# Mixer/feed-forward phase: next block's recurrent-layer steps moved one hidden-tile slot later, and the previous block's output normalisation moved inside layer 1

A Trainium2 kernel in raw Bass, reviewed for correctness before it was run.

## The reference

~~~python
import numpy as np
import jax
import jax.numpy as jnp
def _softmax(x, axis=-1):
    return jax.nn.softmax(x, axis=axis)
def _gelu(x):
    return jax.nn.gelu(x, approximate=True)
def _silu(x):
    return jax.nn.silu(x)
def _sigmoid(x):
    return jax.nn.sigmoid(x)
def _layernorm(x, axis=-1, eps=1e-05):
    m = jnp.mean(x, axis=axis, keepdims=True)
    v = jnp.var(x, axis=axis, keepdims=True)
    return (x - m) / jnp.sqrt(v + eps)
def _scatter_add(tgt, idx, src, axis=0):
    return tgt.at[idx].add(src)
def _segment_sum(src, seg, n):
    return jax.ops.segment_sum(src, seg, n)
kernel_name = 'mk_sandwich_d2_jaxref_r4_0d09eb'
def setup_inputs(seed: int=0):
    np.random.seed(seed)
    _w = jnp.asarray
    def _L0_attn_setup():
        import jax, jax.numpy as jnp
        import numpy as np
        EPS = 1e-05
        key = jax.random.key(seed)
        ks = jax.random.split(key, 7)
        B, T, H = (4, 1024, 256)
        x = jax.random.normal(ks[0], (B, T, H), dtype=jnp.float32)
        gamma = jnp.ones((H,), dtype=jnp.float32)
        beta = jnp.zeros((H,), dtype=jnp.float32)
        s = 1.0 / np.sqrt(H)
        Wg = jax.random.uniform(ks[1], (H, H), minval=-s, maxval=s, dtype=jnp.float32)
        bg = jax.random.uniform(ks[2], (H,), minval=-s, maxval=s, dtype=jnp.float32)
        Wc = jax.random.uniform(ks[3], (H, H), minval=-s, maxval=s, dtype=jnp.float32)
        bc = jax.random.uniform(ks[4], (H,), minval=-s, maxval=s, dtype=jnp.float32)
        return {'x': x, 'gamma': gamma, 'beta': beta, 'Wg': Wg, 'bg': bg, 'Wc': Wc, 'bc': bc}
    _L0_attn_in = _L0_attn_setup()
    def _L0_ffn_setup():
        import jax, jax.numpy as jnp
        import numpy as np
        D_IN, D_HID = (256, 1024)
        def _ternary(key, shape):
            return jax.random.randint(key, shape, -1, 2).astype(jnp.float32)
        def _tlin(x, w, s):
            return jnp.einsum('bsi,oi->bso', x, w) * s
        key = jax.random.key(seed)
        ks = jax.random.split(key, 12)
        inv = lambda fan: 1.0 / np.sqrt(fan).astype(np.float32)
        return {'x': jax.random.normal(ks[0], (4, 512, D_IN), dtype=jnp.float32), 'w1_w': _ternary(ks[1], (D_HID, D_IN)), 'w1_s': jax.random.uniform(ks[2], (D_HID,), dtype=jnp.float32) * inv(D_IN), 'w2_w': _ternary(ks[3], (D_HID, D_IN)), 'w2_s': jax.random.uniform(ks[4], (D_HID,), dtype=jnp.float32) * inv(D_IN), 'h1_w': _ternary(ks[5], (D_HID, D_HID)), 'h1_s': jax.random.uniform(ks[6], (D_HID,), dtype=jnp.float32) * inv(D_HID), 'h2_w': _ternary(ks[7], (D_HID, D_HID)), 'h2_s': jax.random.uniform(ks[8], (D_HID,), dtype=jnp.float32) * inv(D_HID), 'w3_w': _ternary(ks[9], (D_IN, D_HID)), 'w3_s': jax.random.uniform(ks[10], (D_IN,), dtype=jnp.float32) * inv(D_HID)}
    _L0_ffn_in = _L0_ffn_setup()
    def _L1_attn_setup():
        import jax, jax.numpy as jnp
        import numpy as np
        B, T, C, I = (4, 1024, 256, 1024)
        def rmsnorm(x, w, eps=1e-06):
            return x * jax.lax.rsqrt(jnp.mean(x * x, axis=-1, keepdims=True) + eps) * w
        def shift(h):
            return jnp.pad(h, ((0, 0), (1, 0), (0, 0)))[:, :-1]
        def wkv_scan(k, v, w, u):
            ew = jnp.exp(jnp.clip(w, -20.0, 20.0))
            def step(carry, kv):
                a, b = carry
                kt, vt = kv
                ekt = jnp.exp(jnp.clip(u + kt, -20.0, 20.0))
                out = (a + ekt * vt) / (b + ekt + 1e-08)
                ek = jnp.exp(jnp.clip(kt, -20.0, 20.0))
                return ((ew * a + ek * vt, ew * b + ek), out)
            init = (jnp.zeros((k.shape[0], k.shape[2]), jnp.float32), jnp.zeros((k.shape[0], k.shape[2]), jnp.float32))
            _, out = jax.lax.scan(step, init, (k.swapaxes(0, 1), v.swapaxes(0, 1)))
            return out.swapaxes(0, 1)
        key = jax.random.key(seed)
        ks = jax.random.split(key, 16)
        s = 1.0 / np.sqrt(C)
        si = 1.0 / np.sqrt(I)
        return {'x': jax.random.normal(ks[0], (B, T, C), jnp.float32), 'ln1_w': jnp.ones((C,), jnp.float32), 'ln2_w': jnp.ones((C,), jnp.float32), 'time_decay': jax.random.normal(ks[1], (C,), jnp.float32) * 0.1 - 5.0, 'time_first': jax.random.normal(ks[2], (C,), jnp.float32) * 0.01, 'time_mix_k': jnp.full((C,), 0.5, jnp.float32), 'time_mix_v': jnp.full((C,), 0.5, jnp.float32), 'time_mix_r': jnp.full((C,), 0.5, jnp.float32), 'W_key': jax.random.normal(ks[3], (C, C), jnp.float32) * s, 'W_value': jax.random.normal(ks[4], (C, C), jnp.float32) * s, 'W_recept': jax.random.normal(ks[5], (C, C), jnp.float32) * s, 'W_out': jax.random.normal(ks[6], (C, C), jnp.float32) * s, 'time_mix_k2': jnp.full((C,), 0.5, jnp.float32), 'time_mix_r2': jnp.full((C,), 0.5, jnp.float32), 'W_key2': jax.random.normal(ks[7], (C, I), jnp.float32) * s, 'W_value2': jax.random.normal(ks[8], (I, C), jnp.float32) * si, 'W_recept2': jax.random.normal(ks[9], (C, C), jnp.float32) * s}
    _L1_attn_in = _L1_attn_setup()
    def _L1_ffn_setup():
        import jax, jax.numpy as jnp
        import numpy as np
        B, S, H, DFF, E, K = (2, 512, 256, 512, 8, 2)
        def _moe(x, Wg, W1, b1, W2, b2, W3, b3):
            Bm, Sm, Hm = x.shape
            xt = x.reshape(-1, Hm)
            gout = xt @ Wg.T
            topv, topi = jax.lax.top_k(gout, K)
            w = jax.nn.softmax(topv, axis=-1)
            comb = jnp.einsum('tke,tk->te', jax.nn.one_hot(topi, E, dtype=x.dtype), w)
            g = jnp.einsum('th,efh->etf', xt, W1) + b1[:, None, :]
            v = jnp.einsum('th,efh->etf', xt, W2) + b2[:, None, :]
            h = jax.nn.silu(g) * v
            eo = jnp.einsum('etf,ehf->eth', h, W3) + b3[:, None, :]
            out = jnp.einsum('eth,te->th', eo, comb)
            return out.reshape(Bm, Sm, Hm)
        key = jax.random.key(seed)
        ks = jax.random.split(key, 8)
        sc_h = 1.0 / np.sqrt(H)
        sc_f = 1.0 / np.sqrt(DFF)
        x = jax.random.normal(ks[0], (B, S, H), dtype=jnp.float32)
        Wg = jax.random.uniform(ks[1], (E, H), jnp.float32, -sc_h, sc_h)
        W1 = jax.random.uniform(ks[2], (E, DFF, H), jnp.float32, -sc_h, sc_h)
        b1 = jax.random.uniform(ks[3], (E, DFF), jnp.float32, -sc_h, sc_h)
        W2 = jax.random.uniform(ks[4], (E, DFF, H), jnp.float32, -sc_h, sc_h)
        b2 = jax.random.uniform(ks[5], (E, DFF), jnp.float32, -sc_h, sc_h)
        W3 = jax.random.uniform(ks[6], (E, H, DFF), jnp.float32, -sc_f, sc_f)
        b3 = jax.random.uniform(ks[7], (E, H), jnp.float32, -sc_f, sc_f)
        return {'x': x, 'Wg': Wg, 'W1': W1, 'b1': b1, 'W2': W2, 'b2': b2, 'W3': W3, 'b3': b3}
    _L1_ffn_in = _L1_ffn_setup()
    _d = {'L0_attn_x': _L0_attn_in['x'], 'L0_attn_gamma': _L0_attn_in['gamma'], 'L0_attn_beta': _L0_attn_in['beta'], 'L0_attn_Wg': _L0_attn_in['Wg'], 'L0_attn_bg': _L0_attn_in['bg'], 'L0_attn_Wc': _L0_attn_in['Wc'], 'L0_attn_bc': _L0_attn_in['bc'], 'L0_ffn_w1_w': _L0_ffn_in['w1_w'], 'L0_ffn_w1_s': _L0_ffn_in['w1_s'], 'L0_ffn_w2_w': _L0_ffn_in['w2_w'], 'L0_ffn_w2_s': _L0_ffn_in['w2_s'], 'L0_ffn_h1_w': _L0_ffn_in['h1_w'], 'L0_ffn_h1_s': _L0_ffn_in['h1_s'], 'L0_ffn_h2_w': _L0_ffn_in['h2_w'], 'L0_ffn_h2_s': _L0_ffn_in['h2_s'], 'L0_ffn_w3_w': _L0_ffn_in['w3_w'], 'L0_ffn_w3_s': _L0_ffn_in['w3_s'], 'L1_attn_ln1_w': _L1_attn_in['ln1_w'], 'L1_attn_ln2_w': _L1_attn_in['ln2_w'], 'L1_attn_time_decay': _L1_attn_in['time_decay'], 'L1_attn_time_first': _L1_attn_in['time_first'], 'L1_attn_time_mix_k': _L1_attn_in['time_mix_k'], 'L1_attn_time_mix_v': _L1_attn_in['time_mix_v'], 'L1_attn_time_mix_r': _L1_attn_in['time_mix_r'], 'L1_attn_W_key': _L1_attn_in['W_key'], 'L1_attn_W_value': _L1_attn_in['W_value'], 'L1_attn_W_recept': _L1_attn_in['W_recept'], 'L1_attn_W_out': _L1_attn_in['W_out'], 'L1_attn_time_mix_k2': _L1_attn_in['time_mix_k2'], 'L1_attn_time_mix_r2': _L1_attn_in['time_mix_r2'], 'L1_attn_W_key2': _L1_attn_in['W_key2'], 'L1_attn_W_value2': _L1_attn_in['W_value2'], 'L1_attn_W_recept2': _L1_attn_in['W_recept2'], 'L1_ffn_Wg': _L1_ffn_in['Wg'], 'L1_ffn_W1': _L1_ffn_in['W1'], 'L1_ffn_b1': _L1_ffn_in['b1'], 'L1_ffn_W2': _L1_ffn_in['W2'], 'L1_ffn_b2': _L1_ffn_in['b2'], 'L1_ffn_W3': _L1_ffn_in['W3'], 'L1_ffn_b3': _L1_ffn_in['b3']}
    _x0 = _d['L0_attn_x']
    _d['L0_attn_x'] = jax.random.normal(jax.random.fold_in(jax.random.key(seed), 1), (4, 1024, 256), dtype=_x0.dtype)
    del _x0
    return _d
def reference(L0_attn_x, L0_attn_gamma, L0_attn_beta, L0_attn_Wg, L0_attn_bg, L0_attn_Wc, L0_attn_bc, L0_ffn_w1_w, L0_ffn_w1_s, L0_ffn_w2_w, L0_ffn_w2_s, L0_ffn_h1_w, L0_ffn_h1_s, L0_ffn_h2_w, L0_ffn_h2_s, L0_ffn_w3_w, L0_ffn_w3_s, L1_attn_ln1_w, L1_attn_ln2_w, L1_attn_time_decay, L1_attn_time_first, L1_attn_time_mix_k, L1_attn_time_mix_v, L1_attn_time_mix_r, L1_attn_W_key, L1_attn_W_value, L1_attn_W_recept, L1_attn_W_out, L1_attn_time_mix_k2, L1_attn_time_mix_r2, L1_attn_W_key2, L1_attn_W_value2, L1_attn_W_recept2, L1_ffn_Wg, L1_ffn_W1, L1_ffn_b1, L1_ffn_W2, L1_ffn_b2, L1_ffn_W3, L1_ffn_b3):
    def _L0_attn_ref(x, gamma, beta, Wg, bg, Wc, bc):
        import jax, jax.numpy as jnp
        import numpy as np
        EPS = 1e-05
        mu = jnp.mean(x, axis=-1, keepdims=True)
        var = jnp.mean((x - mu) ** 2, axis=-1, keepdims=True)
        normed = (x - mu) * jax.lax.rsqrt(var + EPS) * gamma + beta
        z = jax.nn.sigmoid(jnp.einsum('bth,oh->bto', normed, Wg) + bg)
        c = jnp.einsum('bth,oh->bto', normed, Wc) + bc
        B, T, H = x.shape
        def step(h, zc):
            z_t, c_t = zc
            h = (1.0 - z_t) * h + z_t * c_t
            return (h, h)
        h0 = jnp.zeros((B, H), dtype=x.dtype)
        _, hs = jax.lax.scan(step, h0, (jnp.swapaxes(z, 0, 1), jnp.swapaxes(c, 0, 1)))
        return jnp.swapaxes(hs, 0, 1) + x
    def _L0_ffn_ref(x, w1_w, w1_s, w2_w, w2_s, h1_w, h1_s, h2_w, h2_s, w3_w, w3_s):
        import jax, jax.numpy as jnp
        import numpy as np
        D_IN, D_HID = (256, 1024)
        def _ternary(key, shape):
            return jax.random.randint(key, shape, -1, 2).astype(jnp.float32)
        def _tlin(x, w, s):
            return jnp.einsum('bsi,oi->bso', x, w) * s
        h = jax.nn.silu(_tlin(x, w1_w, w1_s)) * _tlin(x, w2_w, w2_s)
        h = jax.nn.gelu(_tlin(h, h1_w, h1_s), approximate=False)
        h = jax.nn.gelu(_tlin(h, h2_w, h2_s), approximate=False)
        return _tlin(h, w3_w, w3_s)
    def _L1_attn_ref(x, ln1_w, ln2_w, time_decay, time_first, time_mix_k, time_mix_v, time_mix_r, W_key, W_value, W_recept, W_out, time_mix_k2, time_mix_r2, W_key2, W_value2, W_recept2):
        import jax, jax.numpy as jnp
        import numpy as np
        B, T, C, I = (4, 1024, 256, 1024)
        def rmsnorm(x, w, eps=1e-06):
            return x * jax.lax.rsqrt(jnp.mean(x * x, axis=-1, keepdims=True) + eps) * w
        def shift(h):
            return jnp.pad(h, ((0, 0), (1, 0), (0, 0)))[:, :-1]
        def wkv_scan(k, v, w, u):
            ew = jnp.exp(jnp.clip(w, -20.0, 20.0))
            def step(carry, kv):
                a, b = carry
                kt, vt = kv
                ekt = jnp.exp(jnp.clip(u + kt, -20.0, 20.0))
                out = (a + ekt * vt) / (b + ekt + 1e-08)
                ek = jnp.exp(jnp.clip(kt, -20.0, 20.0))
                return ((ew * a + ek * vt, ew * b + ek), out)
            init = (jnp.zeros((k.shape[0], k.shape[2]), jnp.float32), jnp.zeros((k.shape[0], k.shape[2]), jnp.float32))
            _, out = jax.lax.scan(step, init, (k.swapaxes(0, 1), v.swapaxes(0, 1)))
            return out.swapaxes(0, 1)
        h = rmsnorm(x, ln1_w)
        sh = shift(h)
        xk = h * time_mix_k + sh * (1 - time_mix_k)
        xv = h * time_mix_v + sh * (1 - time_mix_v)
        xr = h * time_mix_r + sh * (1 - time_mix_r)
        k = xk @ W_key
        v = xv @ W_value
        r = jax.nn.sigmoid(xr @ W_recept)
        w = -jnp.exp(time_decay)
        u = time_first
        wkv = wkv_scan(k.astype(jnp.float32), v.astype(jnp.float32), w, u).astype(x.dtype)
        x = x + r * wkv @ W_out
        h = rmsnorm(x, ln2_w)
        sh = shift(h)
        xk = h * time_mix_k2 + sh * (1 - time_mix_k2)
        xr = h * time_mix_r2 + sh * (1 - time_mix_r2)
        k2 = jnp.square(jax.nn.relu(xk @ W_key2))
        r2 = jax.nn.sigmoid(xr @ W_recept2)
        return x + r2 * (k2 @ W_value2)
    def _L1_ffn_ref(x, Wg, W1, b1, W2, b2, W3, b3):
        import jax, jax.numpy as jnp
        import numpy as np
        B, S, H, DFF, E, K = (2, 512, 256, 512, 8, 2)
        def _moe(x, Wg, W1, b1, W2, b2, W3, b3):
            Bm, Sm, Hm = x.shape
            xt = x.reshape(-1, Hm)
            gout = xt @ Wg.T
            topv, topi = jax.lax.top_k(gout, K)
            w = jax.nn.softmax(topv, axis=-1)
            comb = jnp.einsum('tke,tk->te', jax.nn.one_hot(topi, E, dtype=x.dtype), w)
            g = jnp.einsum('th,efh->etf', xt, W1) + b1[:, None, :]
            v = jnp.einsum('th,efh->etf', xt, W2) + b2[:, None, :]
            h = jax.nn.silu(g) * v
            eo = jnp.einsum('etf,ehf->eth', h, W3) + b3[:, None, :]
            out = jnp.einsum('eth,te->th', eo, comb)
            return out.reshape(Bm, Sm, Hm)
        return _moe(x, Wg, W1, b1, W2, b2, W3, b3)
    x = L0_attn_x
    x = x + _layernorm(_L0_attn_ref(_layernorm(x, axis=-1), L0_attn_gamma, L0_attn_beta, L0_attn_Wg, L0_attn_bg, L0_attn_Wc, L0_attn_bc), axis=-1)
    x = x + _layernorm(_L0_ffn_ref(_layernorm(x, axis=-1), L0_ffn_w1_w, L0_ffn_w1_s, L0_ffn_w2_w, L0_ffn_w2_s, L0_ffn_h1_w, L0_ffn_h1_s, L0_ffn_h2_w, L0_ffn_h2_s, L0_ffn_w3_w, L0_ffn_w3_s), axis=-1)
    x = x + _layernorm(_L1_attn_ref(_layernorm(x, axis=-1), L1_attn_ln1_w, L1_attn_ln2_w, L1_attn_time_decay, L1_attn_time_first, L1_attn_time_mix_k, L1_attn_time_mix_v, L1_attn_time_mix_r, L1_attn_W_key, L1_attn_W_value, L1_attn_W_recept, L1_attn_W_out, L1_attn_time_mix_k2, L1_attn_time_mix_r2, L1_attn_W_key2, L1_attn_W_value2, L1_attn_W_recept2), axis=-1)
    x = x + _layernorm(_L1_ffn_ref(_layernorm(x, axis=-1), L1_ffn_Wg, L1_ffn_W1, L1_ffn_b1, L1_ffn_W2, L1_ffn_b2, L1_ffn_W3, L1_ffn_b3), axis=-1)
    return x
_drawn_inputs = setup_inputs
def setup_inputs(seed=0):
    import zlib
    import numpy as np
    out = dict(_drawn_inputs(seed))
    spreads = {'L0_attn_gamma': (1.0, 0.2),
     'L0_attn_beta': (0.0, 0.1),
     'L1_attn_ln1_w': (1.0, 0.6),
     'L1_attn_ln2_w': (1.0, 0.2),
     'L1_attn_time_mix_k': (0.5, 0.6),
     'L1_attn_time_mix_v': (0.5, 0.6),
     'L1_attn_time_mix_r': (0.5, 0.6),
     'L1_attn_time_mix_k2': (0.5, 0.2),
     'L1_attn_time_mix_r2': (0.5, 0.597)}
    factors = {'L0_attn_bg': 3.234,
     'L1_attn_time_decay': 5.582,
     'L1_attn_time_first': 200.0,
     'L1_ffn_b1': 2.902,
     'L1_ffn_b2': 2.905}
    for name, (base, spread) in spreads.items():
        noise = np.random.default_rng([zlib.crc32(name.encode()), seed]).standard_normal(out[name].shape)
        drawn = base * np.exp(spread * noise) if base else spread * noise
        out[name] = jnp.asarray(drawn.astype(out[name].dtype))
    for name, factor in factors.items():
        out[name] = (out[name] * factor).astype(out[name].dtype)
    return out
~~~

## The kernel before

This version passed the check below.

Parts that the change does not touch are left out, as marked.

~~~python
import concourse.bass as bass
from concourse import mybir
from contextlib import ExitStack
import numpy as np
fp32 = mybir.dt.float32
fp32r = mybir.dt.float32r
u32 = mybir.dt.uint32
i32 = mybir.dt.int32
bf16 = mybir.dt.bfloat16
ALU = mybir.AluOpType
ACT = mybir.ActivationFunctionType
AX = mybir.AxisListType
ADD, SUB, MUL, MAX, MIN = ALU.add, ALU.subtract, ALU.mult, ALU.max, ALU.min
P = 128
N_TOK = 4096
SEQ = 1024
D = 256
DC = D // P
HID = 1024
HC = HID // P
BLK = 512
TPB = BLK // P
NBLK = N_TOK // BLK
EXP = 8
FF = 512
FC = FF // P
REGION = N_TOK + P
N_TILES = 2 * N_TOK // P + EXP
ROW = D + 4
PARTS = 3
LN_EPS = 1e-5
RMS_EPS = 1e-6
CLIP = (float(np.exp(np.float32(-20.0))), float(np.exp(np.float32(20.0))))
VEC = {}
# ... lines 35 to 40 left out
N_VEC = _at
# ... lines 42 to 56 left out
def build(nc, x_in, vecs_in, w3s_in, wg_in, wc_in, w1_in, w2_in, h1_in, h2_in, w3_in,
# ... lines 58 to 60 left out
    with ctx:
# ... lines 62 to 73 left out
        def sem(name):
            phase_sems.append(nc.alloc_semaphore(name))
# ... lines 76 to 80 left out
        xs_mid = nc.dram_tensor("x_after_ffn", [N_TOK, D], fp32, kind="Internal").ap()
# ... lines 82 to 84 left out
        x3_dram = nc.dram_tensor("x_after_mixing", [N_TOK, D], fp32, kind="Internal").ap()
        x3_blocks = x3_dram.rearrange("(t p) d -> p t d", p=P)
        routed = nc.dram_tensor("routed_rows", [EXP * REGION + P, ROW], fp32, kind="Internal").ap()
        expert_out = nc.dram_tensor("expert_rows", [2 * N_TOK + N_TILES * P, D], fp32, kind="Internal").ap()
# ... lines 89 to 127 left out
        r12 = sb("r12", [P, TPB])
        v2a, r2a = sb("v2a", [P, TPB]), sb("r2a", [P, TPB])
        N_CHK = 7
        chk = sb("chk", [P, N_CHK])
        chk1, chk_all = sb("chk1", [P, 1]), sb("chk_all", [P, 1])
        split_flag = sb("split_flag", [1, 1], u32)
        bank = [ctx.enter_context(nc.psum_tensor(f"bank{n}", [P, BLK], fp32)) for n in range(8)]
# ... lines 135 to 177 left out
        s_p3 = sem("ffn_out_steps")
        s_v4, s_r4 = sem("ffn_out_variances"), sem("ffn_out_roots")
        s_on, s_o2 = sem("ffn_out_normed"), sem("ffn_done")
        s_st = sem("ffn_stored")
# ... lines 182 to 186 left out
        HALF = HC * HID // 2
# ... lines 188 to 194 left out
        EARLY = 5
# ... lines 196 to 224 left out
        def _(pool):
# ... lines 226 to 233 left out
            nc.gpsimd.partition_all_reduce(chk_all[:, :], chk1[:, :], P, bass.bass_isa.ReduceOp.max).then_inc(s_flag1, 1)
            def ffn_out(b, n):
                pool.wait_ge(s_r4, b + 1)
                pool.sem_inc(s_pool_on)
                for t in range(TPB):
                    last = nc.gpsimd.tensor_scalar(o2[:, t, :], o2[:, t, :], mv2[:, t, 0:1], r2a[:, t:t + 1], SUB, MUL)
                last.then_inc(s_on, 1)
                pool.wait_ge(s_on, b + 1)
                pool.wait_ge(s_xa, b + 1)
                nc.gpsimd.tensor_tensor(o2[:, :, :], o2[:, :, :], xa[n][:, :, :], ADD).then_inc(s_o2, 1)
            with pool.Fori(0, NBLK // 2) as i:
                for n in range(2):
                    ffn_out(i * 2 + n, n)
        @block.tensor
        def _(pe):
# ... lines 249 to 253 left out
                        last = nc.tensor.transpose(pt[c][:, t * P:(t + 1) * P], yn[:, t, c * P:(c + 1) * P], ident[:, :])
                    last.then_inc(s_out, 1)
            def p1_transpose(b, first=False):
                if not first:
                    pe.wait_ge(s_ylo, b * DC)
                transpose_in(b, s_yn, s_t1, DC)
            def p1_gates(b, m):
                pe.wait_ge(s_nt, b * DC + 2)
                if m:
                    pe.wait_ge(s_zc, b * DC + m)
                for dst, hi, lo, done in ((pt[0], w_gate_hi, w_gate_lo, s_z), (pt[1], w_cand_hi, w_cand_lo, s_c)):
                    n = 0
                    for c in range(DC):
                        for w, y in ((hi, yt_hi), (lo, yt_hi), (hi, yt_lo)):
                            last = mm(dst[:, :], w[:, c, m * P:(m + 1) * P], y[:, c, :], start=n == 0, stop=n == 3 * DC - 1)
                            n += 1
                    last.then_inc(done, 1)
            def p1_back(b):
                pe.wait_ge(s_scan, b * DC + DC)
                for t in range(TPB):
                    for c in range(DC):
                        last = nc.tensor.transpose(pt[t // 2][:, (t % 2) * D + c * P:(t % 2) * D + (c + 1) * P],
                                                   hs[:, c, t * P:(t + 1) * P], ident[:, :])
                last.then_inc(s_ht, 1)
            def ffn_transpose(b):
                transpose_in(b, s_y2, s_t2, DC)
            def group(dst, w, m, hi, lo, n_k, fast, before=None):
                n = 0
                for k in range(n_k):
                    if before:
                        before(k)
                    for x in (hi, lo):
                        a, y = w[:, k, m * P:(m + 1) * P], x[:, k, :]
                        if not fast:
                            a, y = a.bitcast(fp32), y.bitcast(fp32)
                        last = mm(dst[:, :], a, y, start=n == 0, stop=n == 2 * n_k - 1)
                        n += 1
                return last
            def layer1(b, fast):
                pe.wait_ge(s_ylo, b * DC + DC)
                for m in range(HC):
                    if m >= 2:
                        pe.wait_ge(s_f1, b * HC + m - 1)
                    group(ff[2 * (m % 2)], w1, m, yt_hi, yt_lo, DC, fast).then_inc(s_l1a, 1)
                    group(ff[2 * (m % 2) + 1], w2, m, yt_hi, yt_lo, DC, fast).then_inc(s_l1b, 1)
            def layer2(b, ms, fast):
                for m in ms:
                    if m == 0:
                        pe.wait_ge(s_f1, b * HC + HC - 1)
                    if m >= 4:
                        pe.wait_ge(s_g2, b * HC + m - 3)
                    group(ff[m % 4], h1w, m, ha_hi, ha_lo, HC, fast,
                          (lambda k: pe.wait_ge(s_f1lo, b * HC + k + 1)) if m == 0 else None).then_inc(s_l2, 1)
            def layer3(b, ms, fast):
                for m in ms:
                    if m < 4:
                        pe.wait_ge(s_g2, b * HC + m + 5)
                    else:
                        pe.wait_ge(s_g3, b * HC + m - 3)
                    group(ff[m % 4], h2w, m, hb_hi, hb_lo, HC, fast,
                          (lambda k: pe.wait_ge(s_g2lo, b * HC + k + 1)) if m == 0 else None).then_inc(s_l3, 1)
            def layer4(b, fast):
                for t in range(TPB):
                    n = 0
                    for k in range(HC):
                        if t == 0:
                            pe.wait_ge(s_g3lo, b * HC + k + 1)
                        for x in (ha_hi, ha_lo):
                            a, y = x[:, k, t * P:(t + 1) * P], w3[:, k, :]
                            if not fast:
                                a, y = a.bitcast(fp32), y.bitcast(fp32)
                            last = mm(pyo[t // 2][:, (t % 2) * D:(t % 2 + 1) * D], a, y, start=n == 0, stop=n == 2 * HC - 1)
                            n += 1
                    if t % 2:
                        last.then_inc(s_l4, 1)
            pe.wait_ge(s_ident, 1)
            p1_transpose(0, first=True)
            pe.wait_ge(s_wlo, 2)
            p1_gates(0, 0)
            p1_gates(0, 1)
            p1_back(0)
            ffn_transpose(0)
            pe.wait_ge(s_raw, 16 * 7)
            pe.wait_ge(s_flag, 1)
            needs_split = pe.value_load(split_flag[0:1, 0:1], min_val=0, max_val=1)
            def both(layer, *args):
                with pe.If(needs_split == 0):
                    layer(*args, True)
                with pe.Else():
                    layer(*args, False)
            with pe.Fori(0, NBLK - 1) as i:
                both(layer1, i)
                both(layer2, i, range(0, 2))
                p1_transpose(i + 1)
                both(layer2, i, range(2, 4))
                p1_gates(i + 1, 0)
                both(layer2, i, range(4, 6))
                p1_gates(i + 1, 1)
                both(layer2, i, range(6, 8))
                both(layer3, i, range(0, 4))
                p1_back(i + 1)
                both(layer3, i, range(4, 8))
                ffn_transpose(i + 1)
                both(layer4, i)
            both(layer1, NBLK - 1)
            both(layer2, NBLK - 1, range(8))
            both(layer3, NBLK - 1, range(8))
            both(layer4, NBLK - 1)
        @block.scalar
        def _(act):
            fn = nc.scalar.activation
            def p1_roots(b):
                act.wait_ge(s_v1, b + 1)
                fn(r1a[:, :, :], v1a[:, :, :], ACT.Sqrt).then_inc(s_r1, 1)
            def p1_affine(b):
                for c in range(DC):
                    act.wait_ge(s_t1, b * DC + c + 1)
                    fn(act2[:, c, :], pt[c][:, :], ACT.Identity, scale=vec("gamma", c), bias=vec("beta", c)).then_inc(s_aff, 1)
            def p1_gates(b, m):
                act.wait_ge(s_z, b * DC + m + 1)
                if m == 0:
                    act.wait_ge(s_nt, b * DC + DC)
                else:
                    act.wait_ge(s_scan, b * DC + m)
                fn(act2[:, 0, :], pt[0][:, :], ACT.Sigmoid, bias=vec("bg", m)).then_inc(s_sig, 1)
                fn(act2[:, 1, :], pt[0][:, :], ACT.Sigmoid, bias=neg_bg[:, m:m + 1], scale=-1.0).then_inc(s_sig, 1)
            def roots(b, s_in, s_out, v, r):
                act.wait_ge(s_in, b + 1)
                fn(r, v, ACT.Sqrt).then_inc(s_out, 1)
            def p1_out(b):
                roots(b, s_vo, s_ro, v1a[:, 0, :], r1a[:, 0, :])
                roots(b, s_v2, s_r2, v1a[:, 1, :], r1a[:, 1, :])
            def ffn_in(b):
                for c in range(DC):
                    act.wait_ge(s_t2, b * DC + c + 1)
                    fn(yt_hi[:, c, :], pt[c][:, :], ACT.Copy).then_inc(s_yhi, 1)
            def layer1(b):
                def silu(m):
                    act.wait_ge(s_l1a, b * HC + m + 1)
                    if m >= 2:
                        act.wait_ge(s_f1, b * HC + m - 1)
                    fn(act2[:, m % 2, :], ff[2 * (m % 2)][:, :], ACT.Silu, scale=vec("w1_s", m)).then_inc(s_silu, 1)
                silu(0)
                for m in range(HC):
                    if m + 1 < HC:
                        silu(m + 1)
                    act.wait_ge(s_f1, b * HC + m + 1)
                    fn(ha_hi[:, m, :], f2[:, m % 2, :], ACT.Copy).then_inc(s_f1hi, 1)
            def hidden(b, ms, s_in, s_low, s_out, scale):
                for m in ms:
                    act.wait_ge(s_in, b * HC + m + 1)
                    if m >= 2:
                        act.wait_ge(s_low, b * HC + m - 1)
                    fn(f2[:, m % 2, :], ff[m % 4][:, :], ACT.Gelu, scale=vec(scale, m)).then_inc(s_out, 1)
            def layer2(b, ms):
                hidden(b, ms, s_l2, s_g2lo, s_g2, "h1_s")
            def layer3(b, ms):
                hidden(b, ms, s_l3, s_g3lo, s_g3, "h2_s")
            act.wait_ge(s_const, 32)
            fn(neg_bg[:, :], vecs[:, VEC["bg"]:VEC["bg"] + DC], ACT.Copy, scale=-1.0).then_inc(s_masks, 1)
            p1_roots(0)
            p1_affine(0)
            def round_weights(ns):
                for n in ns:
                    act.wait_ge(s_stage[n], 16)
                    fn(ffn_weights[n][2], ffn_weights[n][1][:, :], ACT.Copy).then_inc(s_round, 1)
            round_weights(range(0, 3))
            act.wait_ge(s_masks, 3)
            p1_gates(0, 0)
            p1_gates(0, 1)
            round_weights(range(3, 5))
            p1_out(0)
            ffn_in(0)
            round_weights(range(5, 7))
            def step(i, first=False):
                layer1(i)
                if not first:
                    roots(i - 1, s_v4, s_r4, v2a[:, :], r2a[:, :])
                p1_roots(i + 1)
                layer2(i, range(0, 2))
                p1_affine(i + 1)
                layer2(i, range(2, 4))
                p1_gates(i + 1, 0)
                layer2(i, range(4, 6))
                p1_gates(i + 1, 1)
                layer2(i, range(6, 8))
                layer3(i, range(0, 4))
                p1_out(i + 1)
                layer3(i, range(4, 8))
                ffn_in(i + 1)
            step(0, True)
            with act.Fori(1, NBLK - 1) as i:
                step(i)
            layer1(NBLK - 1)
            roots(NBLK - 2, s_v4, s_r4, v2a[:, :], r2a[:, :])
            layer2(NBLK - 1, range(8))
            layer3(NBLK - 1, range(8))
            roots(NBLK - 1, s_v4, s_r4, v2a[:, :], r2a[:, :])
        @block.vector
        def _(dve):
            ts, tt, stt, cp = nc.vector.tensor_scalar, nc.vector.tensor_tensor, nc.vector.scalar_tensor_tensor, nc.vector.tensor_copy
            p1, p2, p3 = Steps(dve, s_p1, 16), Steps(dve, s_p2, 3), Steps(dve, s_p3, 3)
            def stats(steps, src, st, mv):
                for t in range(TPB):
                    last = nc.vector.bn_stats(st[:, t, :], src[:, t, :])
                steps.link(last)
                dve.sem_inc(s_dve_on)
                for t in range(TPB):
                    last = nc.vector.bn_aggr(mv[:, t, :], st[:, t, :])
                steps.link(last)
            def recip_var(steps, mv, dst, s_out):
                steps.link(ts(dst, mv[:, :, 1], LN_EPS, None, ADD))
                nc.vector.reciprocal(dst, dst).then_inc(s_out, 1)
            def p1_in(b, n, turn):
                p1.start(b)
                dve.wait_ge(s_x[n], turn * 16 + 16)
                stats(p1, xa[n], st1, mv1)
                p1.link(ts(v1a[:, 0, :], mv1[:, :, 1], LN_EPS, None, ADD))
                p1.link(nc.vector.reciprocal(v1a[:, 0, :], v1a[:, 0, :]))
                p1.link(tt(v1a[:, 1, :], mv1[:, :, 1], v1a[:, 0, :], MUL))
                p1.link(ts(v1a[:, 1, :], v1a[:, 1, :], LN_EPS, None, ADD))
                nc.vector.reciprocal(v1a[:, 1, :], v1a[:, 1, :]).then_inc(s_v1, 1)
                dve.wait_ge(s_r1, b + 1)
                p1.mark(tt(r12[:, :], r1a[:, 0, :], r1a[:, 1, :], MUL))
                p1.link(nc.vector.reciprocal(inv_r2[:, :], r1a[:, 1, :]))
                for t in range(TPB):
                    last = ts(yn[:, t, :], xa[n][:, t, :], mv1[:, t, 0:1], r12[:, t:t + 1], SUB, MUL)
                last.then_inc(s_yn, 1)
            def p1_split(b):
                for c in range(DC):
                    dve.wait_ge(s_aff, b * DC + c + 1)
                    last = cp(yt_hi[:, c, :], act2[:, c, :])
                p1.link(last)
                for c in range(DC):
                    tt(yt_lo[:, c, :], act2[:, c, :], yt_hi[:, c, :].bitcast(fp32), SUB).then_inc(s_nt, 1)
            def p1_scan(b, m):
                dve.wait_ge(s_c, b * DC + m + 1)
                dve.wait_ge(s_sig, (b * DC + m) * 2 + 2)
                stt(zc[:, :], pt[1][:, :], vec("bc", m), act2[:, 0, :], ADD, MUL).then_inc(s_zc, 1)
                dve.wait_ge(s_zc, b * DC + m + 1)
                nc.vector.tensor_tensor_scan(hs[:, m, :], act2[:, 1, :], zc[:, :], carry[:, m:m + 1], MUL, ADD).then_inc(s_scan, 1)
                dve.wait_ge(s_scan, b * DC + m + 1)
                p1.link(tt(carry[:, m:m + 1], hs[:, m, BLK - 1:BLK], carry_on[:, bass.ds(b + 1, 1)], MUL))
            def p1_out(b, n):
                dve.wait_ge(s_ht, b + 1)
                for t in range(TPB):
                    last = stt(o1[:, t, :], yn[:, t, :], inv_r2[:, t:t + 1], pt[t // 2][:, (t % 2) * D:(t % 2 + 1) * D], MUL, ADD)
                p1.link(last)
                stats(p1, o1, st1, mv1)
                recip_var(p1, mv1, v1a[:, 0, :], s_vo)
                dve.wait_ge(s_ro, b + 1)
                for t in range(TPB):
                    last = ts(o1[:, t, :], o1[:, t, :], mv1[:, t, 0:1], r1a[:, 0, t:t + 1], SUB, MUL)
                p1.link(last)
                tt(xa[n][:, :, :], xa[n][:, :, :], o1[:, :, :], ADD).then_inc(s_xa, 1)
                p1.end()
                dve.wait_ge(s_xa, b + 1)
            def ffn_norm(b, n):
                p2.start(b)
                stats(p2, xa[n], st1, mv1)
                recip_var(p2, mv1, v1a[:, 1, :], s_v2)
                dve.wait_ge(s_r2, b + 1)
                for t in range(TPB):
                    last = ts(yn[:, t, :], xa[n][:, t, :], mv1[:, t, 0:1], r1a[:, 1, t:t + 1], SUB, MUL)
                last.then_inc(s_y2, 1)
                p2.end()
            def ffn_in(b):
                for c in range(DC):
                    dve.wait_ge(s_yhi, b * DC + c + 1)
                    tt(yt_lo[:, c, :], pt[c][:, :], yt_hi[:, c, :].bitcast(fp32), SUB).then_inc(s_ylo, 1)
            def layer1(b):
                for m in range(HC):
                    dve.wait_ge(s_l1b, b * HC + m + 1)
                    dve.wait_ge(s_silu, b * HC + m + 1)
                    if m >= 2:
                        dve.wait_ge(s_f1lo, b * HC + m - 1)
                    stt(f2[:, m % 2, :], ff[2 * (m % 2) + 1][:, :], vec("w2_s", m), act2[:, m % 2, :], MUL, MUL).then_inc(s_f1, 1)
                    if m:
                        low1(b, m - 1)
                low1(b, HC - 1)
            def low1(b, m):
                dve.wait_ge(s_f1hi, b * HC + m + 1)
                tt(ha_lo[:, m, :], f2[:, m % 2, :], ha_hi[:, m, :].bitcast(fp32), SUB).then_inc(s_f1lo, 1)
            def hidden(b, ms, s_in, s_high, s_low, hi, lo):
                for m in ms:
                    dve.wait_ge(s_in, b * HC + m + 1)
                    cp(hi[:, m, :], f2[:, m % 2, :]).then_inc(s_high, 1)
                    dve.wait_ge(s_high, b * HC + m + 1)
                    tt(lo[:, m, :], f2[:, m % 2, :], hi[:, m, :].bitcast(fp32), SUB).then_inc(s_low, 1)
            def layer2(b, ms):
                hidden(b, ms, s_g2, s_g2hi, s_g2lo, hb_hi, hb_lo)
            def layer3(b, ms):
                hidden(b, ms, s_g3, s_g3hi, s_g3lo, ha_hi, ha_lo)
            def ffn_scaled(b, first=False):
                if not first:
                    dve.wait_ge(s_st, b * 16)
                for n in range(2):
                    dve.wait_ge(s_l4, 2 * b + n + 1)
                    for t in range(2 * n, 2 * n + 2):
                        last = tt(o2[:, t, :], pyo[n][:, (t % 2) * D:(t % 2 + 1) * D], w3s_row[:, :], MUL)
                last.then_inc(s_y4, 1)
            def ffn_out(b):
                p3.start(b)
                dve.wait_ge(s_y4, b + 1)
                stats(p3, o2, st2, mv2)
                p3.link(ts(v2a[:, :], mv2[:, :, 1], LN_EPS, None, ADD))
                nc.vector.reciprocal(v2a[:, :], v2a[:, :]).then_inc(s_v4, 1)
                p3.end()
            nc.vector.memset(carry[:, :], 0.0)
            nc.vector.memset(carry_on[:, 0:NBLK + 2:2], 0.0).then_inc(s_masks, 1)
            nc.vector.memset(carry_on[:, 1:NBLK + 2:2], 1.0).then_inc(s_masks, 1)
            p1_in(0, 0, 0)
            p1_split(0)
            dve.wait_ge(s_wsplit, 2)
            tt(w_gate_lo[:, :, :], o2[:, 0:2, :], w_gate_hi[:, :, :].bitcast(fp32), SUB).then_inc(s_wlo, 1)
            tt(w_cand_lo[:, :, :], o2[:, 2:4, :], w_cand_hi[:, :, :].bitcast(fp32), SUB).then_inc(s_wlo, 1)
            def weight_check(ns):
                for n in ns:
                    _, staged, rounded = ffn_weights[n]
                    dve.wait_ge(s_round, n + 1)
                    stt(rounded, rounded.bitcast(fp32), 0.0, staged[:, :], ADD, ALU.not_equal,
                        accum_out=chk[:, n:n + 1]).then_inc(s_chk, 1)
            weight_check(range(0, 3))
            dve.wait_ge(s_masks, 3)
            p1_scan(0, 0)
            p1_scan(0, 1)
            weight_check(range(3, 5))
            p1_out(0, 0)
            ffn_norm(0, 0)
            ffn_in(0)
            weight_check(range(5, 7))
            dve.wait_ge(s_chk, 7)
            nc.vector.reduce_sum(chk1[:, :], chk[:, :], axis=AX.X).then_inc(s_flag0, 1)
            dve.wait_ge(s_flag1, 1)
            ts(split_flag[:, :], chk_all[0:1, :], 0.0, None, ALU.is_gt).then_inc(s_flag, 1)
            def step(i, n, turn, first=False):
                layer1(i)
                if not first:
                    ffn_out(i - 1)
                p1_in(i + 1, n, turn)
                layer2(i, range(0, 2))
                p1_split(i + 1)
                layer2(i, range(2, 4))
                p1_scan(i + 1, 0)
                layer2(i, range(4, 6))
                p1_scan(i + 1, 1)
                layer2(i, range(6, 8))
                layer3(i, range(0, 4))
                p1_out(i + 1, n)
                ffn_norm(i + 1, n)
                layer3(i, range(4, 8))
                ffn_in(i + 1)
                ffn_scaled(i, first)
            step(0, 1, 0, True)
            with dve.Fori(1, NBLK // 2) as i:
                step(i * 2 - 1, 0, i)
                step(i * 2, 1, i)
            layer1(NBLK - 1)
            ffn_out(NBLK - 2)
            layer2(NBLK - 1, range(8))
            layer3(NBLK - 1, range(8))
            ffn_scaled(NBLK - 1)
            ffn_out(NBLK - 1)
        block_ctx.close()
        end_phase()
        cursor[0] = shared_from
        kvr = {n: [[sb(f"w_{n}_{when}_{s}", [P, DC, D], fp32r) for s in ("hi", "lo")] for when in ("now", "before")]
               for n in ("k", "v", "r")}
        w_out = [sb(f"w_out_{s}", [P, DC, D], fp32r) for s in ("hi", "lo")]
        w_r2 = [sb(f"w_r2_{s}", [P, DC, D], fp32r) for s in ("hi", "lo")]
        w_k2 = [sb(f"w_k2_{s}", [P, DC, HID], fp32r) for s in ("hi", "lo")]
        w_v2 = [sb(f"w_v2_{s}", [P, HC, D], fp32r) for s in ("hi", "lo")]
        x_pre, x_fin = sb("x_pre", [P, TPB, D]), sb("x_fin", [P, TPB, D])
        y_new, y_res = sb("y_new", [P, TPB, D]), sb("y_res", [P, TPB, D])
        y_rms = sb("y_rms", [P, TPB, D])
        x1 = y_res
        h2n = sb("h2n", [P, TPB, D])
        xr = sb("xr", [P, TPB, ROW])
        EXT = BLK + 2
        hT = [sb(f"hT_{s}", [P, DC, EXT], fp32r) for s in ("hi", "lo")]
        h2T = sb("h2T", [P, DC, EXT])
        ek, ekt, e_r = (sb(n, [P, DC, BLK]) for n in ("ek", "ekt", "e_r"))
        st_a, st_b = sb("st_a", [P, DC, EXT]), sb("st_b", [P, DC, EXT])
        ekv, num = sb("ekv", [P, BLK]), sb("num", [P, DC, BLK])
        rw = [sb(f"rw_{s}", [P, DC, BLK], fp32r) for s in ("hi", "lo")]
        mixf = sb("mixf", [P, 2, BLK])
        d2 = sb("d2", [P, DC, BLK], at=place["h2n"])
        xk2 = [sb(f"xk2_{s}", [P, DC, BLK], fp32r) for s in ("hi", "lo")]
        xr2 = [sb(f"xr2_{s}", [P, DC, BLK], fp32r) for s in ("hi", "lo")]
        kf, kg = sb("kf", [P, 2, BLK]), sb("kg", [P, 2, BLK])
        k2 = [sb(f"k2_{s}", [P, HC, BLK], fp32r) for s in ("hi", "lo")]
        o3 = sb("o3", [P, TPB, D])
        ew = sb("ew", [P, DC])
        one_minus = sb("one_minus", [P, 3 * DC])
        bnA, mvA = sb("bnA", [P, TPB, 6]), sb("mvA", [P, TPB, 2])
        bnB, mvB = sb("bnB", [P, TPB, 6]), sb("mvB", [P, TPB, 2])
        varA, rootA = sb("varA", [P, 2, TPB]), sb("rootA", [P, 2, TPB])
        varB, rootB = sb("varB", [P, TPB]), sb("rootB", [P, TPB])
        varC, rootC = sb("varC", [P, TPB]), sb("rootC", [P, TPB])
        msq, r12A = sb("msq", [P, TPB]), sb("r12A", [P, TPB])
        v0, v1, i0, i1 = (sb(n, [P, TPB]) for n in ("v0", "v1", "i0", "i1"))
        oh0, oh1 = sb("oh0", [P, TPB, EXP]), sb("oh1", [P, TPB, EXP])
        eq, key, g2, pr = (sb(n, [P, TPB, EXP], at=place["ekv"] + 4 * j * TPB * EXP)
                           for j, n in enumerate(("eq", "key", "g2", "pr")))
        chosen = sb("chosen", [P, TPB, EXP], bf16)
        gap, e_gap, gate0, gate1 = (sb(n, [P, TPB]) for n in ("gap", "e_gap", "gate0", "gate1"))
        pos_f, pos_i = sb("pos_f", [P, 2 * TPB]), sb("pos_i", [P, 2 * TPB], i32)
        varD, rootD = sb("varD", [P, TPB]), sb("rootD", [P, TPB])
        xtT = sb("xtT", [P, DC, BLK], at=place["h2n"])
        stage = {}
        at = place["k2_hi"]
        for n, size in (("k", DC * D), ("v", DC * D), ("r", DC * D), ("out", DC * D), ("r2", DC * D),
                        ("k2", DC * HID), ("v2", HC * D)):
            stage[n] = sb(f"stage_{n}", [P, size], at=at)
            at += 4 * size
        fold = [sb(f"fold_{n}", [P, DC * D], at=place["xk2_hi"] + n * 4 * DC * D) for n in range(2)]
        later_weights = (("out", w_out), ("k2", w_k2), ("r2", w_r2), ("v2", w_v2))
        b_t = bank[0:2]
        b_w = bank[2:4]
        b_k, b_r = bank[4], bank[5]
        b_v = bank[6:8]
        c_stage = {n: sem(f"staged_{n}") for n in stage}
        c_prep, c_const = sem("c_prep_steps"), sem("c_constants")
        c_act_const = sem("c_act_constants")
        c_w, c_w2, c_whi = sem("c_weights_split"), sem("c_later_weights_split"), sem("c_weights_high")
        c_fold, c_fhi = sem("c_weights_folded"), sem("c_folded_high")
        c_x, c_xf = sem("c_x_loaded"), sem("c_x_reloaded")
        c_pre, c_va, c_ra, c_y = sem("c_pre_steps"), sem("c_pre_variances"), sem("c_pre_roots"), sem("c_normalized")
        c_yn, c_vread, c_f1 = sem("c_residual_ready"), sem("c_values_read"), sem("c_gated")
        c_yres = sem("c_residual_copied")
        c_t, c_carry, c_hhi, c_hsplit = sem("c_transposed"), sem("c_h_carried"), sem("c_h_high"), sem("c_h_split")
        c_kp, c_vp, c_rp = sem("c_key_product"), sem("c_value_product"), sem("c_recept_product")
        c_ek, c_er = sem("c_exp_key"), sem("c_exp_recept")
        c_scan = sem("c_scan_steps")
        c_rw, c_rwhi, c_rwlo = sem("c_wkv_ready"), sem("c_wkv_high"), sem("c_wkv_low")
        c_wo = sem("c_out_product")
        c_x1s, c_x1, c_vb, c_rb, c_h2n = sem("c_x1_steps"), sem("c_x1_ready"), sem("c_x1_variances"), sem("c_x1_roots"), sem("c_x1_normalized")
        c_t2, c_h2 = sem("c_x1_transposed"), sem("c_h2_affine")
        c_d2, c_mix, c_mixhi, c_mixlo, c_h2c = sem("c_h2_step"), sem("c_mixed"), sem("c_mix_high"), sem("c_mix_low"), sem("c_h2_carried")
        c_k2p, c_relu, c_k2hi, c_k2sq, c_k2lo = sem("c_key2_product"), sem("c_relu"), sem("c_key2_high"), sem("c_key2_squared"), sem("c_key2_low")
        c_r2p, c_r2 = sem("c_recept2_product"), sem("c_recept2_ready")
        c_v2p = sem("c_value2_product")
        c_fin, c_vc, c_rc, c_done, c_st = sem("c_final_steps"), sem("c_final_variances"), sem("c_final_roots"), sem("c_block_done"), sem("c_stored")
        r_pool_on = sem("r_pool_goes_on")
        c_dve_on = sem("c_vector_goes_on")
        r_iota, r_const, r_wg = sem("r_iotas"), sem("r_constants"), sem("r_gate_loaded")
        r_vd, r_rd, r_xt = sem("r_variances"), sem("r_roots"), sem("r_normalized")
        r_t, r_tc, r_g = sem("r_transposed"), sem("r_copied"), sem("r_gate_product")
        r_steps, r_dv, r_ex, r_m, r_rank = sem("r_steps"), sem("r_gap"), sem("r_exp"), sem("r_chosen"), sem("r_rank_product")
        r_run, r_pos, r_sc = sem("r_ranks_read"), sem("r_positions"), sem("r_scattered")
        block_ctx = ExitStack()
# ... lines 705 to 766 left out
        def _(pe):
# ... lines 768 to 781 left out
            def kvr_products(b, m, first=False, second=False):
                pe.wait_ge(c_hsplit, b * DC + DC)
                if m == 0:
                    if not first and not second:
                        pe.wait_ge(c_relu, b * HC - HC)
                else:
# ... lines 788 to 843 left out
            def transpose_in(b):
                if not (isinstance(b, int) and b == 0):
                    pe.wait_ge(c_vread, b * DC)
                transpose(b_v, y_rms, b, c_y, c_t)
            def transpose_mid(b):
                if not (isinstance(b, int) and b == 0):
                    pe.wait_ge(c_f1, b)
                transpose(b_t, h2n, b, c_h2n, c_t2)
# ... lines 852 to 892 left out
        def _(act):
# ... lines 894 to 914 left out
            def h2_affine(b):
                if isinstance(b, int) and b == 0:
                    pass
                else:
# ... lines 919 to 987 left out
            def recept2_out(b):
                if not (isinstance(b, int) and b == 0):
                    act.wait_ge(c_st, b * 16)
                recept2(b)
# ... lines 992 to 1020 left out
        def _(dve):
# ... lines 1022 to 1051 left out
            def b_is_not_first(b):
                return not (isinstance(b, int) and b == 0)
            def h_carry(b):
                if b_is_not_first(b):
# ... lines 1056 to 1297 left out
        WIDE = 2 * FF + D
# ... lines 1299 to 1309 left out
        U = 4
# ... lines 1311 to 1337 left out
        FS = 4
# ... lines 1339 to 1350 left out
        N_EW = len(expert_weights)
# ... lines 1352 to 1417 left out
        def _(pe):
            mm = nc.tensor.matmul
            def rows_in(j, u, turn):
                pe.wait_ge(e_ld[u % U], turn * 16 + 16)
                if not (isinstance(j, int) and j == 0):
                    pe.wait_ge(e_xs, j)
                for c in range(DC):
                    last = nc.tensor.transpose(b_x[:, c * P:(c + 1) * P], rows4[u % U][:, c * P:(c + 1) * P], ident[:, :])
                last.then_inc(e_t, 1)
            def gate_value(j, u):
                e = pe.value_load(expert_reg[0:1, bass.ds(j, 1)], min_val=0, max_val=EXP - 1)
                pe.wait_ge(e_xs, j + 1)
                pe.wait_ge(e_sel, j + 1)
                if not (isinstance(j, int) and j < 2):
                    pe.wait_ge(e_hid, j - 1)
                hi, lo, bf = xT[u % 2]
# ... lines 1434 to 1442 left out
            def hidden_back(j, u):
                pe.wait_ge(e_hid, j + 1)
                if not (isinstance(j, int) and j == 0):
                    pe.wait_ge(e_hs, j)
                for c in range(FC):
                    last = nc.tensor.transpose(b_h[:, c * P:(c + 1) * P], hid[:, c * P:(c + 1) * P], ident[:, :])
                last.then_inc(e_th, 1)
            def out_rows(j, u):
                e = pe.value_load(expert_reg[0:1, bass.ds(j, 1)], min_val=0, max_val=EXP - 1)
                pe.wait_ge(e_hs, j + 1)
                if not (isinstance(j, int) and j < 2):
                    pe.wait_ge(e_ye, j - 1)
                hi, lo, bf = hT4[u % 2]
# ... lines 1456 to 1486 left out
        def _(act):
# ... lines 1488 to 1494 left out
            def gate(j, u):
                act.wait_ge(e_g, j + 1)
                if not (isinstance(j, int) and j == 0):
                    act.wait_ge(e_hid, j)
                fn(silu[:, :], b_gv[u % 2][0][:, :], ACT.Silu).then_inc(e_silu, 1)
# ... lines 1500 to 1502 left out
            def weighted(j, u, turn):
                act.wait_ge(e_y, j + 1)
                act.wait_ge(e_meta, j + 1)
                if not (isinstance(turn, int) and turn == 0):
                    act.wait_ge(e_sc[u % U], turn * 16)
                fn(y4[u % U][:, :], b_y[u % 2][:, 0:D], ACT.Copy, scale=weight4[:, u % U:u % U + 1]).then_inc(e_ye, 1)
# ... lines 1509 to 1534 left out
        def _(dve):
# ... lines 1536 to 1593 left out
            def meta(j, u, turn):
                meta_s.start(j)
                dve.wait_ge(e_ld[u], turn * 16 + 16)
                if not (isinstance(turn, int) and turn == 0):
                    dve.wait_ge(e_sc[u], turn * 16)
                row, c = rows4[u], slice(u, u + 1)
# ... lines 1600 to 1652 left out
_WEIGHTS = {"wg": ("L0_attn_Wg", True), "wc": ("L0_attn_Wc", True), "w1": ("L0_ffn_w1_w", True), "w2": ("L0_ffn_w2_w", True),
# ... lines 1654 to 1656 left out
_VECTORS = {"gamma": "L0_attn_gamma", "beta": "L0_attn_beta", "bg": "L0_attn_bg", "bc": "L0_attn_bc", "w1_s": "L0_ffn_w1_s",
# ... lines 1658 to 1686 left out
def kernel(**inputs):
# ... lines 1688 to 1693 left out
    for name, a in layouts(inputs).items():
        arrays[f"in_{name}_dram"] = a
        args.append(nc.dram_tensor(f"in_{name}_dram", a.shape, _mybir.dt.from_np(a.dtype), kind="ExternalInput").ap())
    args.append(nc.dram_tensor("out_dram", (N_TOK, D), _mybir.dt.float32, kind="ExternalOutput").ap())
# ... lines 1698 to 1701 left out
~~~

## The change

The first phase runs the feed-forward of block i while preparing the gated recurrence of block i+1 on the same engines. This change moves the preparation steps (`p1_in`, `p1_transpose`, `p1_affine`, the gates and scans) one pair of `layer2` tiles later, so that layer 2 starts right after layer 1 and the tensor engine has four tiles queued while the vector engine normalises the next block. The statistics and roots of the previous block's output now sit after the first two tiles of layer 1, where Pool receives them sooner. The arithmetic is meant to stay the same; only the interleaving on the tensor, scalar and vector engines changes.

~~~diff
--- before.py
+++ after.py
@@ -342,15 +342,14 @@
                 with pe.Else():
                     layer(*args, False)
             with pe.Fori(0, NBLK - 1) as i:
                 both(layer1, i)
-                both(layer2, i, range(0, 2))
+                both(layer2, i, range(0, 4))
                 p1_transpose(i + 1)
-                both(layer2, i, range(2, 4))
+                both(layer2, i, range(4, 6))
                 p1_gates(i + 1, 0)
-                both(layer2, i, range(4, 6))
+                both(layer2, i, range(6, 8))
                 p1_gates(i + 1, 1)
-                both(layer2, i, range(6, 8))
                 both(layer3, i, range(0, 4))
                 p1_back(i + 1)
                 both(layer3, i, range(4, 8))
                 ffn_transpose(i + 1)
@@ -386,16 +385,18 @@
             def ffn_in(b):
                 for c in range(DC):
                     act.wait_ge(s_t2, b * DC + c + 1)
                     fn(yt_hi[:, c, :], pt[c][:, :], ACT.Copy).then_inc(s_yhi, 1)
-            def layer1(b):
+            def layer1(b, first=False):
                 def silu(m):
                     act.wait_ge(s_l1a, b * HC + m + 1)
                     if m >= 2:
                         act.wait_ge(s_f1, b * HC + m - 1)
                     fn(act2[:, m % 2, :], ff[2 * (m % 2)][:, :], ACT.Silu, scale=vec("w1_s", m)).then_inc(s_silu, 1)
                 silu(0)
                 for m in range(HC):
+                    if m == 2 and not first:
+                        roots(b - 1, s_v4, s_r4, v2a[:, :], r2a[:, :])
                     if m + 1 < HC:
                         silu(m + 1)
                     act.wait_ge(s_f1, b * HC + m + 1)
                     fn(ha_hi[:, m, :], f2[:, m % 2, :], ACT.Copy).then_inc(s_f1hi, 1)
@@ -425,28 +426,25 @@
             p1_out(0)
             ffn_in(0)
             round_weights(range(5, 7))
             def step(i, first=False):
-                layer1(i)
-                if not first:
-                    roots(i - 1, s_v4, s_r4, v2a[:, :], r2a[:, :])
+                layer1(i, first)
+                layer2(i, range(0, 2))
                 p1_roots(i + 1)
-                layer2(i, range(0, 2))
+                layer2(i, range(2, 4))
                 p1_affine(i + 1)
-                layer2(i, range(2, 4))
+                layer2(i, range(4, 6))
                 p1_gates(i + 1, 0)
-                layer2(i, range(4, 6))
+                layer2(i, range(6, 8))
                 p1_gates(i + 1, 1)
-                layer2(i, range(6, 8))
                 layer3(i, range(0, 4))
                 p1_out(i + 1)
                 layer3(i, range(4, 8))
                 ffn_in(i + 1)
             step(0, True)
             with act.Fori(1, NBLK - 1) as i:
                 step(i)
             layer1(NBLK - 1)
-            roots(NBLK - 2, s_v4, s_r4, v2a[:, :], r2a[:, :])
             layer2(NBLK - 1, range(8))
             layer3(NBLK - 1, range(8))
             roots(NBLK - 1, s_v4, s_r4, v2a[:, :], r2a[:, :])
         @block.vector
@@ -520,10 +518,12 @@
             def ffn_in(b):
                 for c in range(DC):
                     dve.wait_ge(s_yhi, b * DC + c + 1)
                     tt(yt_lo[:, c, :], pt[c][:, :], yt_hi[:, c, :].bitcast(fp32), SUB).then_inc(s_ylo, 1)
-            def layer1(b):
+            def layer1(b, first=False):
                 for m in range(HC):
+                    if m == 2 and not first:
+                        ffn_out(b - 1)
                     dve.wait_ge(s_l1b, b * HC + m + 1)
                     dve.wait_ge(s_silu, b * HC + m + 1)
                     if m >= 2:
                         dve.wait_ge(s_f1lo, b * HC + m - 1)
@@ -586,19 +586,17 @@
             nc.vector.reduce_sum(chk1[:, :], chk[:, :], axis=AX.X).then_inc(s_flag0, 1)
             dve.wait_ge(s_flag1, 1)
             ts(split_flag[:, :], chk_all[0:1, :], 0.0, None, ALU.is_gt).then_inc(s_flag, 1)
             def step(i, n, turn, first=False):
-                layer1(i)
-                if not first:
-                    ffn_out(i - 1)
+                layer1(i, first)
+                layer2(i, range(0, 2))
                 p1_in(i + 1, n, turn)
-                layer2(i, range(0, 2))
+                layer2(i, range(2, 4))
                 p1_split(i + 1)
-                layer2(i, range(2, 4))
+                layer2(i, range(4, 6))
                 p1_scan(i + 1, 0)
-                layer2(i, range(4, 6))
+                layer2(i, range(6, 8))
                 p1_scan(i + 1, 1)
-                layer2(i, range(6, 8))
                 layer3(i, range(0, 4))
                 p1_out(i + 1, n)
                 ffn_norm(i + 1, n)
                 layer3(i, range(4, 8))
@@ -608,9 +606,8 @@
             with dve.Fori(1, NBLK // 2) as i:
                 step(i * 2 - 1, 0, i)
                 step(i * 2, 1, i)
             layer1(NBLK - 1)
-            ffn_out(NBLK - 2)
             layer2(NBLK - 1, range(8))
             layer3(NBLK - 1, range(8))
             ffn_scaled(NBLK - 1)
             ffn_out(NBLK - 1)
~~~

## The check

The check is the build for the chip, then a run in the instruction-level simulator with its race detector on. The run must end, and the outputs must be finite and agree with the reference within bounds. The ways it can end:

A. it passes
B. a data race: two accesses to the same memory (SBUF, PSUM or DRAM) that nothing orders, a PSUM bank conflict among them
C. a semaphore race: a wait that different increments can meet, or an increment or clear that is not ordered with a wait and can change what the wait sees
D. deadlock or hang: instructions wait on each other for ever, whether the build finds the cycle, the simulator stops, or the run times out
E. NaN or inf turns up in an output or on the way
F. wrong values: finite, but they differ from the reference by more than the check allows
G. a read of memory that was never written or still holds another tile's data, or an access out of bounds
H. the build refuses the kernel: no space, an operand or instruction that the hardware rules do not allow, or a check of the builder such as low-precision accumulation
I. the chip stops the program with an error

## The review, before the run

The main risk is deadlock, because three in-order streams were permuted. One trip after the change, block i:

- PE: layer1, layer2 0–3, transpose(i+1), layer2 4–5, gates 0, layer2 6–7, gates 1, layer3 0–3, and so on.
- ACT: layer1, layer2 0–1, p1_roots, layer2 2–3, affine, layer2 4–5, gates 0, layer2 6–7, gates 1, layer3.
- DVE: layer1, layer2 0–1, p1_in, layer2 2–3, split, layer2 4–5, scan 0, layer2 6–7, scan 1, layer3.

**PE layer2 0–3 in one run.** Only `m >= 4` waits on `s_g2`. Tiles 0–3 need `s_f1` and the eight `s_f1lo` counts, all produced inside layer1. ff[2] and ff[3] are free because `s_f1lo` = 8 implies layer1's tile 7 was read.

**transpose(i+1).** It waits on `s_yn` from p1_in, which follows DVE layer2 0–1. Those need `s_g2` 1 and 2, from PE work already issued. p1_in and p1_roots exchange `s_v1` and `s_r1` at matching positions.

**ACT layer2 2–3.** It needs `s_g2lo` 1 and 2, done before p1_in. DVE layer2 2–3 needs `s_g2` 3 and 4, which ACT issues before affine. PE tiles 4 and 5 need `s_g2` 1 and 2.

**Gates 0.** PE waits `s_nt`, and split precedes DVE layer2 4–5. PE tiles 6 and 7 need `s_g2` 3 and 4. ACT tiles 6 and 7 need `s_g2lo` 5 and 6, issued before scan 0.

**Gates 1.** It needs `s_zc` from scan 0, ahead of DVE layer2 6–7. Layer3 tile 0 needs `s_g2` 5 and `s_g2lo` 8, all issued before scan 1. No cycle.

**The moved `ffn_out(b - 1)` and `roots(b - 1)`.** This place deserves the least trust, since two engines handshake in mid-layer. DVE reaches it after `low1(b, 0)`, which needs `s_f1hi` 1 from ACT's m=0 trip. ACT reaches `roots` after its m=1 trip, which needs `s_f1` 2; DVE has already issued that. ACT then waits `s_v4` >= b, and DVE produces it without needing silu(3). `s_y4` >= b comes from `ffn_scaled(b-1)`, earlier on the same engine.

**Counts.** With NBLK = 8, step 0 passes `first=True` and skips. Steps 1–6 handle outputs 0–5, the tail `layer1(NBLK - 1)` handles 6, and the explicit last call handles 7. ACT and DVE agree, so Pool gets eight `s_r4` increments. p3 still has three links per block. p1 still has 6+1+1+1+2+5 = 16.

**v2a, r2a, mv2, o2.** Pool's reads of the older block are closed by `dve.wait_ge(s_st, b * 16)` in `ffn_scaled`, which precedes `ffn_out` for that block. ACT's r2a write sits behind `s_v4`.

**xa.** The p1_in(i+1) load reuses the buffer of block i-1. Pool's release depends on roots(i-1), which is now earlier than before.

**act2.** Affine overwrites it after ACT has waited `s_f1` = 8. Gates 0 waits `s_nt`, gates 1 waits `s_scan`. The next silu follows p1_out's `s_vo`.

**f2.** Gelu tiles 0 and 1 carry no `s_low` wait, but `s_l2` 1 implies all eight `s_f1lo`. Layer3 tile 0 is covered likewise by `s_g2lo`.

**yt_hi, yt_lo.** Split overwrites them after DVE saw all eight `s_l1b`, so PE layer1 has finished reading.

**pt banks.** The chain `s_ylo`, `s_t1`, `s_aff`, `s_nt`, `s_zc`/`s_sig`, `s_scan` is unchanged. The ff, pt and pyo names are used as separate sets, so the new overlap adds no bank conflict.

**ha, hb.** DVE's hb writes follow `s_l2` of this block, which is after PE's previous layer3. The ha overwrite in layer3 follows `s_l3`, after layer2.

Values, shapes, dtypes and the order of arithmetic within each result are unchanged. No new buffer is read before its write. What remains is hidden aliasing in omitted allocations or an unseen wait on the load queue.

A 91%, B 3%, C 1%, D 3%, E 0.3%, F 0.7%, G 0.5%, H 0.4%, I 0.1%.

Forecast: A.

## The result

The version passed the check.

## An earlier try

An earlier version of this change deadlocked:

~~~text
DeadlockException: Deadlock detected!
simulate(): machine quiescent with 13 timeline(s) still parked — deadlock:
  core 0 I-10171: parked on SemWait { wait: SyncWait { sync_type: semaphore, id: 167, ant_name: Some("ffn_done"), wait_mode: sem_ge_reg, wait_value: None, wait_reg: Some("SP_tmp_146") }, receive_overhead_ns: 0 }
  core 0 I-211: parked on SemWait { wait: SyncWait { sync_type: semaphore, id: 165, ant_name: Some("ffn_out_roots"), wait_mode: sem_ge_reg, wait_value: None, wait_reg: Some("Pool_tmp_208") }, receive_overhead_ns: 8 }
  core 0 I-2359: parked on SemWait { wait: SyncWait { sync_type: semaphore, id: 152, ant_name: Some("h1_product"), wait_mode: sem_ge_imm, wait_value: Some(7), wait_reg: None }, receive_overhead_ns: 4 }
  core 0 I-2870: parked on SemWait { wait: SyncWait { sync_type: semaphore, id: 154, ant_name: Some("gelu1_ready"), wait_mode: sem_ge_imm, wait_value: Some(7), wait_reg: None }, receive_overhead_ns: 7 }
  core 0 I-2872: parked on DeviceAcquire { device: Engine { engine: DVE, component: WAIT_STAGE }, role: OTHER, parts: DeviceParts { mask: 65535, mode: 0 } }
[cut]
~~~

From that version to this one:

~~~diff
--- before.py
+++ after.py
@@ -337,19 +337,19 @@
             pe.wait_ge(s_flag, 1)
             needs_split = pe.value_load(split_flag[0:1, 0:1], min_val=0, max_val=1)
             def both(layer, *args):
                 with pe.If(needs_split == 0):
                     layer(*args, True)
                 with pe.Else():
                     layer(*args, False)
             with pe.Fori(0, NBLK - 1) as i:
                 both(layer1, i)
-                both(layer2, i, range(0, 2))
+                both(layer2, i, range(0, 4))
                 p1_transpose(i + 1)
                 both(layer2, i, range(4, 6))
                 p1_gates(i + 1, 0)
                 both(layer2, i, range(6, 8))
                 p1_gates(i + 1, 1)
                 both(layer3, i, range(0, 4))
                 p1_back(i + 1)
                 both(layer3, i, range(4, 8))
                 ffn_transpose(i + 1)
~~~

## Which parts matter

Each of these was run through the same check:

- the change without its part at lines 346 to 352 (from `both(layer2, i, range(0, 2))`) of the kernel before: passed the check
- the change without its part at lines 398 to 439 (from `if m + 1 < HC:`) of the kernel before: deadlocked ("DeadlockException: Deadlock detected! / simulate(): machine quiescent with 35 timeline(s) still parked — deadlock: /   core 0 I-10233: parked on SemWait { wait: SyncWait { sync_type: semaphore, id: 167, ant_name: Some("ffn_done"), wait_mode: sem_ge_reg, wait_value: None, wait_reg: Some("SP_tmp_146") }, receive_overhead_ns: 0 }")

## Why

The change permutes three in-order streams. It holds because each wait traced below has its increment earlier in some stream that does not depend on that wait.

**PE may run four tiles.** In `layer2`, only `if m >= 4:` waits on `s_g2`. Tiles 0 to 3 need layer 1's `s_f1` and, at tile 0, the eight `s_f1lo` counts. `p1_transpose(i + 1)` then needs `s_yn` from `p1_in`. On DVE, `p1_in` comes after `layer2(i, range(0, 2))`, whose products PE has already issued. The run with the old PE order and the new ACT and DVE orders passed, so queuing four tiles is not needed to pass this check. Old PE order still issues tiles 0–1 before the transpose, 2–3 before gates 0, 4–5 before gates 1 and 6–7 before `p1_back`, as the DVE order requires.

**A dropped tile pair stops everything.** The earlier try had `range(0, 2)`, then `range(4, 6)` and `range(6, 8)`. In trip 0 PE therefore raises `s_l2` six times.
- ACT's tile 6 in `step(0, True)` waits for 0·8 + 6 + 1 = 7, which fits the printed `h1_product` wait of 7.
- DVE's tile 6 waits for `s_g2` to reach 7, which ACT would raise only after that wait. This fits `gelu1_ready` at 7. The lines that bind these two names are left out.
- By the code, PE passes `s_g2` >= 5 at layer 3 tile 0, then stops in `before(k)` at k = 6, wanting `s_g2lo` = 7. DVE has made six. PE's next `s_l2` increment lies in trip 1, behind that wait.

The final version restores the pair and passes. Without the deadlock the short version would still have been wrong: ACT's third gelu reads `ff[2]`, while PE's third product of layer 2 would be tile 4, written to `ff[0]` (not run).

**ACT and DVE must move together.** The run without the ACT part deadlocked. The code gives the place in step 0. ACT issues `p1_roots(1)`, which waits for `s_v1` >= 2, before `layer2(0, range(0, 2))`. DVE issues `layer2(0, range(0, 2))`, which waits for `s_g2` >= 1, before the `p1_in(1)` that raises `s_v1`. Each waits for something that follows the other's wait. In the passing version both place tiles 0–1 first and the pair `s_v1`/`s_r1` after.

**The handshake inside layer 1.** DVE's `ffn_out(b - 1)` at m = 2 needs `s_y4` from its own earlier `ffn_scaled` and waits for no later silu. ACT's `roots` at m = 2 follows its wait for two `s_f1` counts of the block, which DVE gives before `ffn_out`. Blocks 0–5 come from steps 1–6, block 6 from the tail `layer1`, block 7 from the last explicit call: eight on each engine. Keeping an old tail call as well, `roots(NBLK - 2, ...)` on ACT or `ffn_out(NBLK - 2)` on DVE, would have made that engine's count nine (not run).

**Buffers.** From block 1 on, DVE writes `v2a` and `o2` for block b after `dve.wait_ge(s_st, b * 16)`. `yt_hi` is overwritten by `p1_split` after DVE has seen all eight `s_l1b`. Layer 2's first two gelus may overwrite `f2`, because the first `s_l2` of a block implies all eight `s_f1lo`.

**Not settled.** No run isolates the move of `ffn_out` and `roots`. The ACT run also lacked the tail `roots`, so it would have come up short later even without the step 0 stall. That stall is read from code order, since only the SP wait is printed. Nothing shown measures speed.

## On a chip

No run on a chip is shown. The Trainium skill's page "ScalarE: Activation LUTs" says a switch to a different table set costs about 2.7 µs. `Sqrt` now stands between two `Silu` calls in layer 1, and the page does not name the set of `Silu`, so whether the new order is faster is open. The semaphore order argued above rests on the code and the simulator run.

## The review in hindsight

The forecast was right. The deciding steps were the two order checks: "Only `m >= 4` waits on `s_g2`", and "p1_in and p1_roots exchange `s_v1` and `s_r1` at matching positions". The second is exactly what the run with the old ACT order breaks, and that run deadlocked.

The check of each later tile pair against its counts takes PE to issue tiles 0–3 in one run, where the earlier try left out tiles 2–3.

The review ranked the mid-layer `ffn_out`/`roots` handshake as least trusted. The two failing runs, read with the code, point elsewhere: to the place of `p1_roots` against layer 2's first two tiles, and to the completeness of PE's tile ranges. No run tests the handshake alone. The review did not say outright that PE's ranges cover 0 to 7 exactly once, though its listing of the trip shows it. This is a small gap in emphasis, with no wrong step behind it.

## What to carry to other kernels

When a step is moved along several in-order streams, list each engine's new order side by side and check that no chain of waits closes on itself, starting with each pair of engines; leaving ACT in its old order deadlocked here, while leaving PE in its old order passed. Then check that the split loop ranges still cover every tile exactly once on the producer, because counted waits can turn one missing pair into a hang. Count calls skipped by a `first` flag and calls removed from the tail together, per engine.
